# A change to a kernel

A Trainium2 kernel in raw Bass. Each change is traced through the code before it is run; then its result is given, and at the end why.

## The inputs

From the reference program:

~~~python
kernel_name = 'mk_early_fusion_d1_tok_img1024_r4_497c3c'
~~~

The reference program's inputs, by name, type and shape:

~~~text
x: float32 [64, 3, 224, 224]
txt: float32 [64, 32, 256]
L0_tok_W1: float32 [768, 256]
L0_tok_b1: float32 [256]
L0_tok_W2: float32 [256, 256]
L0_tok_b2: float32 [256]
L0_attn_ln1_w: float32 [256]
L0_attn_Wq: float32 [256, 256]
L0_attn_Wk: float32 [256, 256]
L0_attn_Wv: float32 [256, 256]
L0_attn_rel_bias: float32 [32, 16]
L0_attn_scale: float32 [16]
L0_attn_Wo: float32 [256, 256]
L0_attn_ln2_w: float32 [256]
L0_attn_W1: float32 [256, 1024]
L0_attn_W2: float32 [1024, 256]
L0_ffn_Wr: float32 [256, 8]
L0_ffn_W1: float32 [8, 256, 1024]
L0_ffn_b1: float32 [8, 1024]
L0_ffn_W2: float32 [8, 1024, 256]
L0_ffn_b2: float32 [8, 256]
~~~

## The kernel

This version passes the check below. Parts that the changes do not touch are left out, as marked.

~~~python
import concourse.bass as bass
from concourse import mybir
from contextlib import ExitStack
import numpy as np
def relative_bucket_runs(distances, buckets, max_distance):
    exact = buckets // 2
    n = np.arange(1, distances, dtype=np.int32)
    large = exact + (np.log(n.astype(np.float32) / np.float32(exact))
                     / np.float32(np.log(max_distance / exact)) * np.float32(buckets - exact)).astype(np.int32)
    bucket = np.where(n < exact, n, np.minimum(large, buckets - 1))
    runs = []
    for d, k in zip(n.tolist(), bucket.tolist()):
# ... lines 13 to 17 left out
class Chain:
    def __init__(self, eng, sem, wait_apart):
        self.wait_apart = wait_apart
        self.eng, self.sem, self.base, self.n, self.loops = eng, sem, 0, 0, []
    def step(self, ins, apart=False):
        ins.then_inc(self.sem, 1)
        self.n += 1
        value = self.base + self.n
        if apart and not isinstance(value, int):
            value = self.eng.snap(self.eng.to_reg(value))
            self.wait_apart()
        self.eng.wait_ge(self.sem, value)
    def enter(self, trip, steps):
        self.loops.append((self.base, self.n, steps))
        self.base, self.n = trip * steps + (self.base + self.n), 0
    def leave(self, trips):
        base, n, steps = self.loops.pop()
        assert self.n == steps, (self.n, steps)
        self.base, self.n = base, n + trips * steps
def early_fusion_kernel(nc, x, txt, tok_W1, tok_b1, tok_W2, tok_b2, ln1_w, Wq, Wk, Wv, rel_bias, scale, Wo,
                        ln2_w, W1, W2, Wr, fW1, fb1, fW2, fb2, out):
    F32, BF16, F16, I32, U32 = mybir.dt.float32, mybir.dt.bfloat16, mybir.dt.float16, mybir.dt.int32, mybir.dt.uint32
    ALU, ACT, AX = mybir.AluOpType, mybir.ActivationFunctionType, mybir.AxisListType
    B, C, IMG, _ = x.shape
    TXT, D = txt.shape[1], txt.shape[2]
    PS = 16
    GP = IMG // PS
    NP_ = GP * GP
    S = NP_ + TXT
    T = S // 2
# ... lines 48 to 51 left out
    W = NT * T
    NTILES = N // T
    H = scale.shape[0]
    HD = D // H
    HV = HD + 1
    HP = 64
    NBUCK = rel_bias.shape[0]
    KC = D // 128
    HID = W1.shape[1]
    MC = HID // 128
    NE = Wr.shape[1]
    CAP = max(4, -(-2 * N // NE))
    GROUPS = CAP // W
    SLOTC = CAP // T
    R = 128 // NE
    GT = NTILES // R
# ... lines 68 to 81 left out
    with ctx:
        def sb(name, shape, dt=F32, stack=ctx):
            return stack.enter_context(nc.sbuf_tensor(name, shape, dt))
        def sem(name):
            return ctx.enter_context(nc.semaphore(name))
        logits = sb("logits", [T, NTILES, NE])
        ident = sb("ident", [128, 128])
        group_ones = sb("group_ones", [128, 128])
        earlier_ones = sb("earlier_ones", [128, 128])
        diff = sb("diff", [128, 128], I32)
        difff = sb("difff", [128, 128])
        neg_half = sb("neg_half", [T, 128])
        ln_eps = sb("ln_eps", [T, 128])
        rms_eps = sb("rms_eps", [T, 128])
        tok_p = sb("tok_p", [T, 1])
        tok_pi = sb("tok_pi", [T, 1], I32)
        diff_low = sb("diff_low", [128, 128], I32)
# ... lines 99 to 104 stand in the diff
            return sb(name, shape, dt, p1)
        w1t = s1("w1t", [2 * KROW, HALF, D])
        w2t = s1("w2t", [128, KC, D])
        b1t = s1("b1t", [128, KC])
        b2t = s1("b2t", [T, D])
        wqkv = s1("wqkv", [128, KC, 3 * D])
        wo = s1("wo", [128, KC, D])
        w1m = s1("w1m", [128, KC, HID])
        w2m = s1("w2m", [128, MC, D])
# ... lines 114 to 159 left out
        def s2(name, shape, dt=F32):
            return sb(name, shape, dt)
# ... lines 162 to 175 left out
        need = s2("need", [128, 2])
        posi = s2("posi", [T, NTILES, NE], I32)
        posh = s2("posh", [T, NTILES, NE], I32)
        slot_a = s2("slot_a", [T, NE + 1, NTILES], BF16)
        slot_b = s2("slot_b", [T, NE + 1, NTILES], BF16)
        oh_b = [s2(f"oh_b{k}", [T, LT, T], BF16) for k in range(2)]
        oh_a = [s2(f"oh_a{k}", [T, LT, 2, SLOTC], BF16) for k in range(2)]
        eq_a = [s2(f"eq_a{k}", [T, LT, SLOTC], BF16) for k in range(2)]
        zero_w = s2("zero_w", [T, T], BF16)
        idx_t = s2("idx_t", [T, 32])
        idx_all = s2("idx_all", [T, (NE + 1) * 32], U32)
        idx_cur = [s2(f"idx_cur{k}", [T, NT], U32) for k in range(2)]
        we1 = [s2(f"we1_{k}", [128, KC, HID]) for k in range(2)]
# ... lines 189 to 196 stand in the diff
            return ctx.enter_context(nc.psum_tensor(name, shape, F32))
        G = [pb(f"G{k}", [128, 512]) for k in range(2)]
        SC = [pb(f"SC{k}", [128, 2, 512]) for k in range(2)]
        Y = [pb(f"Y{k}", [128, 512]) for k in range(2)]
        tok_in, qkv_in, weights_in, consts_in = sem("tok_in"), sem("qkv_in"), sem("weights_in"), sem("consts_in")
        pool_consts = sem("pool_consts")
        zrow_ready, rows_out, toeplitz_in = sem("zrow_ready"), sem("rows_out"), sem("toeplitz_in")
        table_diff, table_exp, setup_done = sem("table_diff"), sem("table_exp"), sem("setup_done")
        img_in = [sem(f"img_in{b}") for b in range(2)]
        text_in = sem("text_in")
        filled = [sem(f"filled{k}") for k in range(2)]
        evacuated = [sem(f"evacuated{k}") for k in range(2)]
        ln1_stats, ln1_scales, xs_done = sem("ln1_stats"), sem("ln1_scales"), sem("xs_done")
        qk_scaled, qk_high, qk_copied, qk_normed = sem("qk_scaled"), sem("qk_high"), sem("qk_copied"), sem("qk_normed")
        scores_done, exp_done, probs_done, pv_done, y_normed = (
            sem("scores_done"), sem("exp_done"), sem("probs_done"), sem("pv_done"), sem("y_normed"))
        h0_kept, xa_done = sem("h0_kept"), sem("xa_done")
        hy_done, y2_sums, r2_done = sem("hy_done"), sem("y2_sums"), sem("r2_done")
        ln2_stats, ln2_scales, xn2_done = sem("ln2_stats"), sem("ln2_scales"), sem("xn2_done")
        h1_stored, xn2_stored = sem("h1_stored"), sem("xn2_stored")
        dve_step, pool_step = sem("dve_step"), sem("pool_step")
        exps_done, score_ready, score_stored = sem("exps_done"), sem("score_ready"), sem("score_stored")
        shifted = sem("shifted")
        scoreT_filled, counts_ready, counts_summed = sem("scoreT_filled"), sem("counts_ready"), sem("counts_summed")
        offs_ready, offs_summed, pos_ready, posT_filled, pos_copied = (
            sem("offs_ready"), sem("offs_summed"), sem("pos_ready"), sem("posT_filled"), sem("pos_copied"))
        phase2_init = sem("phase2_init")
        onehot_ready, onehot_used, list_filled, list_done = (
            sem("onehot_ready"), sem("onehot_used"), sem("list_filled"), sem("list_done"))
        idx_ready = sem("idx_ready")
        gathered = [sem(f"gathered{k}") for k in range(2)]
        scattered = [sem(f"scattered{k}") for k in range(2)]
        expert_in = [sem(f"expert_in{k}") for k in range(2)]
        fb2_in = sem("fb2_in")
# ... lines 231 to 236 stand in the diff
            "qkv": ([("qk", 0), ("qk", 2), ("v", 0)], [("qk", 1), ("qk", 3), ("v", 1)]),
            "qkT": [("qkT", c) for c in range(H // 2)],
            "after": ([("yT", 1), ("wo", 0), ("y2T", 0)], [("yT", 0), ("wo", 1), ("y2T", 1)]),
            "router": [("x2T", 0), ("x2T", 1), ("rtT", 0), ("rt", 0)],
        }
        EARLY = 3
        w1_blocks = lambda k, lo, hi: [("w1", m) for m in range(lo, hi) if m % 2 == k]
        body = (
            [("tok2", 0)] + BANKED["after"][0] + w1_blocks(0, 0, EARLY) + BANKED["front"][0] + BANKED["qkv"][0]
            + w1_blocks(0, EARLY, MC) + [("w2", 0), ("w2", 1)] + BANKED["router"],
            [("yT", 0), ("tok2", 1)] + BANKED["after"][1][1:] + w1_blocks(1, 0, EARLY) + BANKED["front"][1]
            + w1_blocks(1, EARLY, EARLY + 1) + BANKED["qkv"][1] + w1_blocks(1, EARLY + 1, MC) + BANKED["qkT"],
# ... lines 249 to 257 left out
        class Part:
# ... lines 259 to 267 left out
            def bank(self, *key):
# ... lines 269 to 272 left out
            def wait_filled(self, eng, *key):
                eng.wait_ge(filled[self.bank(*key)], self.count(*key))
            def wait_evacuated(self, eng, *key):
                eng.wait_ge(evacuated[self.bank(*key)], self.count(*key))
            def wait_free(self, eng, *key):
                k = self.bank(*key)
                n = self.order[k].index(key)
                if self.kind != "first" or n >= 1:
                    eng.wait_ge(evacuated[k], self.base[k] + n)
# ... lines 282 to 285 left out
        def pe_block(part, key, ins):
            ins.then_inc(filled[part.bank(*key)], 1)
# ... lines 288 to 305 left out
        def pe_tok2(part, j, b):
# ... lines 307 to 314 left out
            for half in range(2):
                n = T if half == 0 else LASTP
                at = b * NP_ + half * T
# ... lines 318 to 355 left out
        def pe_scores(part, j, g, first):
# ... lines 357 to 361 left out
            for hh in range(2):
                lo = HP * hh
                rows = slice(lo, lo + HP)
# ... lines 365 to 399 left out
        def pe_w2(part, pieces):
            for n in pieces:
                b, t = n // 8, n // 4
                if n == 0:
                    for m in range(MC - 2, MC):
                        part.wait_evacuated(pe, "w1", m)
                if n % 8 == 0:
                    part.wait_free(pe, "w2", b)
                at = (t % 2) * D
# ... lines 409 to 418 left out
        for m, steps in ((0, {11: 2, 12: 1, 13: 2, 14: 2, 15: 1, 16: 3, 17: 1, 18: 2, 19: 1, 24: 1}),
                         (1, {26: 3, 27: 3, 28: 3, 29: 3, 30: 2, 31: 2})):
            at = 0
# ... lines 422 to 438 left out
        def pe_attention(part, j):
            first = part.kind == "first"
            w2 = (lambda lo: None) if first else (lambda lo: pe_w2(part, range(lo, lo + 2)))
# ... lines 442 to 489 left out
        def pe_rt(part):
            copied = part.count("rtT", 0)
            if not isinstance(copied, int):
                copied = pe.snap(pe.to_reg(copied))
                wait_apart(pe)
            pe.wait_ge(evacuated[part.bank("rtT", 0)], copied)
            for t in range(NT):
                last = pe.transpose(part.g("rt", 0)[0:T, t * NE:(t + 1) * NE], logitsT[:, t * T:(t + 1) * T],
                                    ident[0:NE, 0:NE])
            pe_block(part, ("rt", 0), last)
        G2 = [G[0], G[1], SC[0][:, 0, :], SC[0][:, 1, :]]
        BLK = {**{("w1", m): m for m in range(MC)}, ("w2", 0): MC, ("xT", 0): MC + 1, ("xT", 1): MC + 2,
# ... lines 502 to 507 stand in the diff
            return n * (NBLK // 4) + ((2 + BLK[key]) // 4 + 1)
        def wait_evacuated2(eng, n, key):
            eng.wait_ge(evacuated2[bank2(key)], count2(n, key) + 1)
        def wait_free2(eng, n, key):
            eng.wait_ge(evacuated2[bank2(key)], n * (NBLK // 4) + ((2 + BLK[key]) // 4 + 1))
        def wait_apart(eng):
            eng.wait_ge(pool_consts, 6)
        block = ctx.enter_context(nc.Block())
        @block.sync
        def _(sp):
            for half in range(2):
                for c in range(C):
                    src = tok_W1[c * PS * PS:(c + 1) * PS * PS, :].rearrange("(y x) d -> y x d", x=PS)
                    lo = half * KROW + c * PS
                    sp.dma_start(w1t[lo:lo + PS, :, :], src[:, half * HALF:(half + 1) * HALF, :]).then_inc(tok_in, 16)
            def load_images(j):
                for b in range(2):
                    for half in range(2):
                        for c in range(C):
                            lo = half * KROW + c * PS
                            src = x[2 * j + b] if isinstance(j, int) else x[bass.ds(2 * j + b, 1)].rearrange("o c y x -> (o c) y x")
                            src = src[c].rearrange("(g r) x -> r g x", r=PS)
                            n = IMG - half * HALF
                            dst = img[b][lo:lo + PS, :].rearrange("p (g x) -> p g x", x=IMG)
                            sp.dma_start(dst[:, :, 0:n], src[:, :, half * HALF:]).then_inc(img_in[b], 16)
            def load_text(j):
                if not (isinstance(j, int) and j == 0):
                    sp.wait_ge(h0_kept, j)
                    sp.wait_ge(xa_done, j)
                src = txt[2 * j:2 * j + 2] if isinstance(j, int) else txt[bass.ds(2 * j, 2)]
                sp.dma_start(h0[LASTP:T, 1:NT:2, :], src.rearrange("b s d -> s b d")).then_inc(text_in, 16)
            def store_h1(part, j):
                part.wait_evacuated(sp, "w2", 1)
                dst = out_rows[bass.ds(j * W, W)] if not isinstance(j, int) else out_rows[j * W:(j + 1) * W]
                sp.dma_start(dst.rearrange("(t p) d -> p t d", p=T), hy[:, :, :]).then_inc(h1_stored, 16)
            def store_xn2(j):
                sp.wait_ge(xn2_done, j + 2)
                dst = xd[bass.ds(j * W, W), 0:D] if not isinstance(j, int) else xd[j * W:(j + 1) * W, 0:D]
                sp.dma_start(dst.rearrange("(t p) d -> p t d", p=T), xn2[:, :, :]).then_inc(xn2_stored, 16)
            load_images(0)
            sp.dma_start(w2t[:, :, :], tok_W2.rearrange("(c p) n -> p c n", p=128)).then_inc(tok_in, 16)
            sp.dma_start(b2t[:, :], tok_b2.partition_broadcast(T)).then_inc(tok_in, 16)
            load_text(0)
            for k, src in enumerate((Wq, Wk, Wv)):
                sp.dma_start(wqkv[:, :, k * D:(k + 1) * D], src.rearrange("(c p) n -> p c n", p=128)).then_inc(qkv_in, 16)
            sp.wait_ge(zrow_ready, 1)
            pitch = 2 * S - 1 + T
            sp.dma_start(bass.AP(zrow_d, 0, [[T * pitch, H], [pitch + 1, T], [1, 2 * S - 1]]),
                         zrow[:, :].unsqueeze(1).to_broadcast([H, T, 2 * S - 1])).then_inc(rows_out, 16)
            sp.dma_start(mrow_d[:, :], mrow[:, :]).then_inc(rows_out, 16)
            sp.wait_ge(rows_out, 32)
            toep = lambda h, n: bass.AP(zrow_d, h * T * pitch + S - 1, [[pitch, T], [T * pitch, H // 2], [1, n]])
            mx = lambda h, o, n: bass.AP(mrow_d, h * S + o, [[0, T], [S, H // 2], [1, n]])
            for k in range(2):
                h = k * (H // 2)
                m = mtmp[k][:, 0:H // 2 * QW].rearrange("p (h q) -> p h q", q=QW)
                sp.dma_start(bias_t[:, h:h + H // 2, 0:S], toep(h, S)).then_inc(toeplitz_in, 16)
                sp.dma_start(bias_t[:, h:h + H // 2, S:QW], toep(h, T)).then_inc(toeplitz_in, 16)
                sp.dma_start(m[:, :, 0:S], mx(h, 0, S)).then_inc(toeplitz_in, 16)
                sp.dma_start(m[:, :, S:QW], mx(h, T, T)).then_inc(toeplitz_in, 16)
            for dst, src in ((wo, Wo), (w1m, W1), (w2m, W2), (wr, Wr)):
                sp.dma_start(dst[:, :, :], src.rearrange("(c p) n -> p c n", p=128)).then_inc(weights_in, 16)
            first = Part("first", 0)
            first.wait_filled(sp, "tok1", 1)
            load_images(1)
            load_text(1)
            first.wait_filled(sp, "next", 1)
            load_images(2)
            with sp.Fori(1, PAIRS - 2) as i:
                part = Part("body", i)
                load_text(i + 1)
                store_h1(part, i - 1)
                store_xn2(i - 1)
                part.wait_filled(sp, "next", 1)
                load_images(i + 2)
            load_text(PAIRS - 1)
            for i, kind in ((PAIRS - 2, "body"), (PAIRS - 1, "final"), (PAIRS, "last")):
# ... lines 585 to 601 stand in the diff
        @block.tensor
        def _(eng):
            pe.wait_ge(tok_in, 16 * (2 * C + 2))
            pe.wait_ge(pool_consts, 6)
            part = Part("first", 0)
            for m in range(KC):
# ... lines 608 to 637 left out
            for m in range(MC):
# ... lines 639 to 644 left out
            pe_rt(part)
            pe.wait_ge(score_ready, 2)
            for g in range(GT):
                last = pe.transpose(SC[1][:, g // 4, (g % 4) * T:(g % 4 + 1) * T], by_group[:, g, :],
                                    ident[0:T, 0:T])
            last.then_inc(scoreT_filled, 1)
# ... lines 651 to 656 stand in the diff
            pe.wait_ge(offs_ready, 1)
            pe.matmul(Y[1][:, 3:4], earlier_ones[:, :], cnt[:, 3:4], start=True, stop=True).then_inc(offs_summed, 1)
            pe.wait_ge(pos_ready, 1)
            for g in range(GT):
                last = pe.transpose(SC[1][0:T, g // 4, (g % 4) * 128:(g % 4 + 1) * 128], rank[:, g * T:(g + 1) * T],
                                    ident[:, :])
            last.then_inc(posT_filled, 1)
            def clear_list():
                pe.matmul(Y[0][0:T, 0:2 * SLOTC], zero_w[:, :], iota_b[:, 0:2 * SLOTC],
                          start=True, stop=False, skip_group_check=True)
            def list_part(k, n):
                pe.wait_ge(onehot_ready, n + 1)
                for t in range(LT):
                    last = pe.matmul(Y[0][0:T, 0:2 * SLOTC], oh_b[k][:, t, :],
# ... lines 671 to 673 left out
            def row_transposes(k, banks):
                for c in range(KC):
                    for t in range(NT):
                        last = pe.transpose(G2[banks[c]][:, t * T:(t + 1) * T], xg[k][:, t, c * 128:(c + 1) * 128],
                                            ident[0:T, 0:T])
                    last.then_inc(filled2[banks[c]], 1)
            def w1_block(eb, n, m):
# ... lines 681 to 688 stand in the diff
                for m in range(MC // 2):
                    w1_block(eb, n, m)
# ... lines 691 to 698 stand in the diff
                        for c in range(KC):
                            wait_free2(pe, n, ("xT", c))
                        row_transposes(1 - k, [bank2(("xT", c)) for c in range(KC)])
                    key = ("w2", b)
                    wait_free2(pe, n, key)
# ... lines 704 to 712 stand in the diff
            pe.wait_ge(onehot_ready, 1)
            clear_list()
            for p in range(GROUPS):
                list_part(p % 2, p)
            pe.wait_ge(gathered[0], 16 * NT)
            row_transposes(0, [0, 1])
            for c in range(KC):
                pe.wait_ge(evacuated2[c], 2)
# ... lines 721 to 727 stand in the diff
                        for k in range(2):
                            group(eb, e * (GROUPS // 2) + q, k)
        act = nc.scalar
        def act_evacuate(part, key, dst, cols=W):
            part.wait_filled(act, *key)
            act.copy(dst, part.g(*key)[0:dst.shape[0], 0:cols]).then_inc(evacuated[part.bank(*key)], 1)
        @block.scalar
        def _(eng):
            with nc.allow_non_contiguous_dma(reason="small vectors of weights"):
                act.dma_start(relb[:, :], rel_bias.rearrange("k h -> h k")).then_inc(consts_in, 16)
                act.dma_start(sc_col[:, :], scale.rearrange("(h o) -> h o", o=1)).then_inc(consts_in, 16)
                act.dma_start(sc_bc[:, :], scale.partition_broadcast(T)).then_inc(consts_in, 16)
# ... lines 740 to 742 left out
                for e in range(NE):
                    act.dma_start(fb1c[:, e, :], fb1[e].rearrange("(m p) -> p m", p=128)).then_inc(consts_in, 16)
            def qkT_evacuate(eng, part, c):
                part.wait_filled(eng, "qkT", c)
                eng.copy(qkT[:, c, :, :].rearrange("p s w -> p (s w)"),
                         part.g("qkT", c)[:, 0:W].bitcast(F16)).then_inc(evacuated[part.bank("qkT", c)], 1)
            def silu(part, key):
                part.wait_filled(act, *key)
                act.activation(hid[:, key[1], :], part.g(*key)[:, 0:2 * NP_], ACT.Silu,
                               bias=b1t[:, key[1]:key[1] + 1]).then_inc(evacuated[part.bank(*key)], 1)
# ... lines 753 to 755 left out
            def queries_keys(part, j):
# ... lines 757 to 760 left out
                for b in range(2):
                    part.wait_filled(act, "v", b)
                    src = part.g("v", b)[0:T, :].rearrange("p (t h d) -> p t h d", t=2, d=HD)
                    act.copy(v1[:, 2 * b:2 * b + 2, :, 0:HD], src).then_inc(evacuated[part.bank("v", b)], 1)
            def high_parts(j, tiles):
                for t in tiles:
                    act.wait_ge(qk_scaled, NT * j + (t + 1))
                    src = qkraw[:, t, :].rearrange("p (h d) -> p h d", d=HD)
                    act.copy(qkp[:, t, :, 0:HD], src).then_inc(qk_high, 1)
            def exps(part, j):
                first = part.kind == "first"
                qkT_evacuate(act, part, 0)
                for g in range(NG):
# ... lines 774 to 776 left out
                    act.activation(p0[g % 2][:, :, :], SC[g % 2][0:T, :, 0:QW], ACT.Exp).then_inc(exp_done, 1)
# ... lines 778 to 784 left out
            def squares(part):
                for b in range(2):
                    part.wait_evacuated(act, "wo", b)
                    for half in range(2):
                        t = 2 * b + half
                        last = act.activation(junk[:, t, :], y2[:, t, :], ACT.Square, scale=D ** -0.5,
                                              accum_out=ss2[:, t:t + 1])
# ... lines 792 to 795 left out
            def relu(part, ms):
                for m in ms:
                    part.wait_filled(act, "w1", m)
                    act.activation(hT[:, m, :], part.g("w1", m)[:, 0:W], ACT.Relu).then_inc(evacuated[part.bank("w1", m)], 1)
# ... lines 800 to 814 left out
            def iteration(part, i):
# ... lines 816 to 824 left out
                relu(part, [MC - 2])
                high_parts(i, range(3, NT))
                relu(part, [MC - 1])
                exps(part, i)
            with eng.Fori(1, PAIRS - 1) as i:
# ... lines 830 to 832 left out
            yT_evacuate(part)
            y2_transposed(part)
            squares(part)
            relu(part, range(4))
            for c in range(KC):
# ... lines 838 to 857 stand in the diff
            chain = Chain(dve, dve_step, lambda: wait_apart(dve))
            step = chain.step
            dve.wait_ge(pool_consts, 6)
            dve.tensor_scalar(diff_low[:, :], diff[:, :], NE - 1, None, ALU.bitwise_and)
            step(dve.tensor_scalar(difff[:, :], diff[:, :], 128.0, None, ALU.is_gt))
            step(dve.tensor_scalar(group_ones[:, :], diff_low[:, :], 0.0, None, ALU.is_equal))
            dve.tensor_tensor(earlier_ones[:, :], difff[:, :], group_ones[:, :], ALU.mult)
# ... lines 865 to 907 left out
            def evacuate(part, key, dst, cols=W):
                part.wait_filled(dve, *key)
                dve.tensor_copy(dst, part.g(*key)[0:dst.shape[0], 0:cols]).then_inc(evacuated[part.bank(*key)], 1)
# ... lines 911 to 917 left out
            def front_a(part, j, first):
                if not first:
                    dve.wait_ge(h0_kept, j)
                for b in range(2):
                    part.wait_filled(dve, "tok2", b)
                    dve.tensor_tensor(h0[:, 2 * b, :], part.g("tok2", b)[0:T, 0:D], b2t[:, :], ALU.add)
                    dve.tensor_tensor(h0[0:LASTP, 2 * b + 1, :], part.g("tok2", b)[0:LASTP, D:2 * D],
                                      b2t[0:LASTP, :], ALU.add).then_inc(evacuated[part.bank("tok2", b)], 1)
# ... lines 926 to 942 left out
            def qk_norm(part, j):
# ... lines 944 to 963 left out
                for t in range(NT):
                    dve.wait_ge(qk_high, NT * j + (t + 1))
                    for s, at in ((0, HD), (H, 2 * HD)):
                        src = qkraw[:, t, s * HD:(s + H) * HD].rearrange("p (h d) -> p h d", d=HD)
# ... lines 968 to 986 left out
            def relu(part, ms):
                for m in ms:
                    part.wait_filled(dve, "w1", m)
                    dve.tensor_scalar(hT[:, m, :], part.g("w1", m)[:, 0:W], 0.0, None,
                                      ALU.max).then_inc(evacuated[part.bank("w1", m)], 1)
            def mlp_out(part, j, b):
                dve.wait_ge(r2_done, j + 1)
                dve.wait_ge(hy_done, 2 * (j + 1))
                part.wait_filled(dve, "w2", b)
                for half in range(2):
                    t = 2 * b + half
                    last = dve.scalar_tensor_tensor(hy[:, t, :], part.g("w2", b)[0:T, half * D:(half + 1) * D],
                                                    r2[:, t:t + 1], hy[:, t, :], ALU.mult, ALU.add)
                last.then_inc(evacuated[part.bank("w2", b)], 1)
                if b == 1:
                    part.wait_evacuated(dve, "w2", b)
# ... lines 1003 to 1012 left out
            def router_out(part, j):
                part.wait_filled(dve, "rt", 0)
                at = NT * j
                dst = logits[:, at:at + NT, :] if isinstance(j, int) else logits[:, bass.ds(at, NT), :]
                dve.tensor_copy(dst, part.g("rt", 0)[0:T, 0:NT * NE].rearrange(
                    "p (t e) -> p t e", e=NE)).then_inc(evacuated[part.bank("rt", 0)], 1)
            def tail(part, j):
                for b in range(2):
                    part.wait_filled(dve, "wo", b)
                    dve.tensor_tensor(y2[:, 2 * b:2 * b + 2, :], part.g("wo", b)[0:T, :].rearrange("p (t d) -> p t d", d=D),
                                      xa[:, 2 * b:2 * b + 2, :], ALU.add).then_inc(evacuated[part.bank("wo", b)], 1)
            def masked_probs(part, j):
                first = part.kind == "first"
                qkT_evacuate(part, 1)
                for g in range(NG):
# ... lines 1028 to 1031 left out
                    dve.tensor_tensor(pm[g % 2][:, :, :], p0[g % 2][:, :, :], bias_t[:, 2 * pair:2 * pair + 2, :],
                                      ALU.mult).then_inc(probs_done, 1)
# ... lines 1034 to 1068 left out
            relu(part, range(4, MC))
# ... lines 1070 to 1073 left out
            router_out(part, j)
            part.wait_evacuated(dve, "rt", 0)
            dve.wait_ge(h1_stored, 16 * (PAIRS + 1))
            dve.wait_ge(xn2_stored, 16 * (PAIRS + 1))
            dve.reduce_max(smax[:, :], logits[:, :, :], AX.X).then_inc(phase2_init, 1)
            dve.wait_ge(phase2_init, 1)
# ... lines 1080 to 1085 stand in the diff
            step(dve.memset(zero_w[:, :], 0.0))
            step(dve.tensor_copy(biti[:, :], bitv[:, :]))
            dve.wait_ge(exps_done, 1)
            step(dve.reduce_sum(smax[:, :], score[:, :, :], AX.X))
            step(dve.reciprocal(smax[:, :], smax[:, :]))
            dve.tensor_tensor(score[:, :, :], score[:, :, :], smax[:, :].unsqueeze(2).to_broadcast([T, NTILES, NE]),
                              ALU.mult).then_inc(score_ready, 1)
# ... lines 1093 to 1099 left out
            with eng.Fori(0, 30) as k:
                chain.enter(k, 5)
                step(dve.tensor_tensor(cand[:, :], thr[:, :], biti[:, :], ALU.bitwise_or))
                dve.tensor_scalar(hit[:, :], scoreT[:, :], cand[:, :].bitcast(F32), None, ALU.is_ge, ALU.add,
                                  accum_out=cnt[:, 0:1]).then_inc(counts_ready, 1)
# ... lines 1105 to 1112 left out
            dve.tensor_scalar(equal[:, :], scoreT[:, :], tf, None, ALU.is_equal, ALU.add,
                              accum_out=cnt[:, 2:3]).then_inc(counts_ready, 1)
# ... lines 1115 to 1120 left out
            dve.scalar_tensor_tensor(above[:, :], above[:, :], 0.0, hit[:, :], ALU.add, ALU.add,
                                     accum_out=cnt[:, 3:4]).then_inc(offs_ready, 1)
# ... lines 1123 to 1126 left out
            dve.tensor_scalar(rank[:, :], rank[:, :], -1.0, None, ALU.add).then_inc(pos_ready, 1)
            dve.wait_ge(posT_filled, 1)
            for k in range(2):
                src = SC[1][0:T, k, :].rearrange("p (g r e) -> p g r e", g=GT // 2, e=NE)
# ... lines 1131 to 1139 left out
            def onehots(k, n, tile_at, wait=True):
# ... lines 1141 to 1143 left out
                as_ = flat_a[:, bass.ds(n * LT, LT)].unsqueeze(2).to_broadcast([T, LT, SLOTC])
                ts = iota_b[:, bass.ds(tile_at, LT)].unsqueeze(2).to_broadcast([T, LT, SLOTC])
                dve.tensor_tensor(oh_b[k][:, :, :], bs, iota_b[:, 0:T].unsqueeze(1).to_broadcast([T, LT, T]), ALU.is_equal)
                step(dve.tensor_tensor(eq_a[k][:, :, :], as_, iota_b[:, 0:SLOTC].unsqueeze(1).to_broadcast([T, LT, SLOTC]),
                                       ALU.is_equal))
                dve.tensor_scalar(oh_a[k][:, :, 0, :], eq_a[k][:, :, :], tok_p[:, 0:1], None, ALU.mult)
                dve.tensor_tensor(oh_a[k][:, :, 1, :], eq_a[k][:, :, :], ts, ALU.mult).then_inc(onehot_ready, 1)
            def close_list(e):
                dve.wait_ge(onehot_used, (e + 1) * GROUPS)
                step(dve.tensor_scalar(idx_t[:, :], Y[0][0:T, SLOTC:2 * SLOTC], float(T), None, ALU.mult))
                dst = idx_all[:, bass.ds(e * SLOTC, SLOTC)]
                dve.tensor_tensor(dst, idx_t[:, :], Y[0][0:T, 0:SLOTC], ALU.add).then_inc(list_done, 1)
# ... lines 1156 to 1175 stand in the diff
                        last = dve.tensor_scalar(contrib[k][:, t, :], biased[:, half, :],
                                                 xg[k][:, t, bass.ds(e + D, 1)], None, ALU.mult)
                    if b == 1:
# ... lines 1179 to 1197 stand in the diff
            chain = Chain(pool, pool_step, lambda: wait_apart(pool))
            step = chain.step
            for s in (xn2_stored, h1_stored):
# ... lines 1201 to 1206 stand in the diff
            step(pool.memset(first_col[:, :], 0.0))
            pool.memset(first_col[:, 0:1], 1.0).then_inc(pool_consts, 1)
            pool.memset(ln_eps[:, :], LN_EPS)
            pool.memset(rms_eps[:, :], RMS_EPS)
            pool.memset(neg_half[:, :], -0.5).then_inc(pool_consts, 1)
# ... lines 1212 to 1215 left out
            def rsqrt(dst, src, n):
                return pool.tensor_tensor(dst, src, neg_half[0:T, 0:n], ALU.pow)
            def first_norm(j):
# ... lines 1219 to 1225 left out
                pool.tensor_tensor(lt[:, 5, :], lt[:, 4, :], lt[:, 1, :], ALU.mult).then_inc(ln1_scales, 1)
            def residuals(part, j):
                pool.wait_ge(h1_stored, 16 * (j + 1))
                pool.wait_ge(xn2_done, j + 1)
                for b in range(2):
                    part.wait_evacuated(pool, "wo", b)
                    ts = slice(2 * b, 2 * b + 2)
                    pool.tensor_tensor(hy[:, ts, :], y2[:, ts, :], h0_copy[:, ts, :], ALU.add).then_inc(hy_done, 1)
# ... lines 1234 to 1243 left out
            def high_parts_again(j):
                for t in range(NT):
# ... lines 1246 to 1250 left out
                    src = qkraw[:, t, 0:D].rearrange("p (h d) -> p h d", d=HD)
# ... lines 1252 to 1271 left out
            def gather(n, k):
                step(pool.tensor_copy(idx_cur[k][:, :], idx_all[:, bass.ds(n * NT, NT)]), apart=True)
                for t in range(NT):
                    pool.indirect_dma_start(
                        out=xg[k][:, t, :], out_offset=None, in_=xd[:, :],
                        in_offset=bass.IndirectOffsetOnAxis(ap=idx_cur[k][:, t:t + 1], axis=0)).then_inc(gathered[k], 16)
            def scatter(n, k):
# ... lines 1279 to 1284 left out
                for t in range(NT):
                    pool.indirect_dma_start(
                        out=out_rows, out_offset=bass.IndirectOffsetOnAxis(ap=idx_cur[k][:, t:t + 1], axis=0),
                        in_=contrib[k][:, t, :], in_offset=None, compute_op=ALU.add).then_inc(scattered[k], 16)
            def group(half_n, k):
                n = half_n * 2 + k
                pool.wait_ge(contrib_done, n + 1)
                before = (half_n + k) * (16 * NT)
                if not isinstance(before, int) or before:
                    pool.wait_ge(scattered[1 - k], before)
                gather(n + 1, 1 - k)
                scatter(n, k)
            def expert(e, first):
# ... lines 1298 to 1311 left out
                half_n = e * (GROUPS // 2) + (GROUPS // 2 - 1)
# ... lines 1313 to 1343 left out
    for i, (shape, dtype) in enumerate(_OUTS):
# ... lines 1345 to 1349 left out
~~~

## The check

Each version is built for the chip and then run in the instruction-level simulator with its race detector on. The run must end, and the outputs must be finite and agree with the reference within bounds. A version can fail by a data race, a semaphore race, a deadlock, NaN or inf, wrong values, a read of memory that it has not written, or a refusal by the build. The simulator fills memory that was never written with NaN and refuses most reads of bytes that still belong to an earlier tile.

## Change 1, to the kernel above

~~~diff
--- before.py
+++ after.py
@@ -99,6 +99,7 @@
         iota_i = sb("iota_i", [T, 128], I32)
         iota_b = sb("iota_b", [T, 128], BF16)
         first_col = sb("first_col", [T, T])
+        all_ones = sb("all_ones", [128, 128])
         fb1c = sb("fb1c", [128, NE, MC])
         p1 = ExitStack()
         def s1(name, shape, dt=F32):
@@ -189,8 +190,17 @@
         we2 = [s2(f"we2_{k}", [128, MC, D]) for k in range(2)]
         fb2b = s2("fb2b", [T, NE, D])
         xg = [s2(f"xg{k}", [T, NT, XW]) for k in range(2)]
-        xgT = s2("xgT", [128, KC, W])
+        xgT = s2("xgT", [128, 2, KC, W], F16)
         hTe = s2("hTe", [128, MC, W])
+        hTs = s2("hTs", [128, 2, MC, W], F16)
+        ws1 = [s2(f"ws1_{k}", [128, 2, KC, HID], F16) for k in range(2)]
+        ws2 = [s2(f"ws2_{k}", [128, 2, MC, D], F16) for k in range(2)]
+        sumsq = s2("sumsq", [128, 3, NE])
+        b1sq = s2("b1sq", [128, NE, MC])
+        norms = s2("norms", [128, 3, NE])
+        half_exp = s2("half_exp", [128, 3, NE], I32)
+        scales = s2("scales", [128, 3, NE], I32)
+        unscales = s2("unscales", [128, 4, NE], I32)
         biased = s2("biased", [T, 2, D])
         contrib = [s2(f"contrib{k}", [T, NT, D]) for k in range(2)]
         def pb(name, shape):
@@ -231,6 +241,9 @@
         filled2 = [sem(f"filled2_{k}") for k in range(4)]
         evacuated2 = [sem(f"evacuated2_{k}") for k in range(4)]
         contrib_done = sem("contrib_done")
+        squares_done, norms_summed, scales_ready = sem("squares_done"), sem("norms_summed"), sem("scales_ready")
+        split_high, split_done = sem("split_high"), sem("split_done")
+        h_high, h_split, x_high = sem("h_high"), sem("h_split"), sem("x_high")
         QKV = [("qk", 0), ("qk", 1), ("qk", 2), ("qk", 3), ("v", 0), ("v", 1)]
         BANKED = {
             "front": ([("xsT", 1)], [("xsT", 0)]),
@@ -502,6 +515,19 @@
                ("w2", 1): MC + 3}
         NBLK = len(BLK)
         assert NBLK % 4 == 0
+        PARTS = ((0, 0), (0, 1), (1, 0))
+        LOADS = NE // 2 * 32
+        PIECES = 8
+        def piece(buffers, p):
+            flat = buffers[p // 4].rearrange("p a b -> p (a b)")
+            n = flat.shape[1] // 4
+            return flat[:, (p % 4) * n:(p % 4 + 1) * n]
+        def split_pieces(eb, part, p):
+            return piece((ws1[eb][:, part, :, :], ws2[eb][:, part, :, :]), p)
+        def scale_at(tensor, kind, e, rows=128):
+            flat = tensor[0:rows, :, :].rearrange("p k e -> p (k e)").bitcast(F32)
+            at = e + kind * NE
+            return flat[:, at:at + 1] if isinstance(at, int) else flat[:, bass.ds(at, 1)]
         def bank2(key):
             return (2 + BLK[key]) % 4
         def count2(n, key):
@@ -585,17 +611,24 @@
                 store_h1(Part(kind, i), i - 1)
                 store_xn2(i - 1)
             sp.wait_ge(phase2_init, 1)
+            def load_expert(e):
+                src = min(e, NE - 1)
+                sp.dma_start(we1[e % 2][:, :, :], fW1[src].rearrange("(c p) n -> p c n", p=128)).then_inc(expert_in[e % 2], 16)
+                sp.dma_start(we2[e % 2][:, :, :], fW2[src].rearrange("(c p) n -> p c n", p=128)).then_inc(expert_in[e % 2], 16)
             for e in range(2):
-                sp.dma_start(we1[e][:, :, :], fW1[e].rearrange("(c p) n -> p c n", p=128)).then_inc(expert_in[e], 16)
-                sp.dma_start(we2[e][:, :, :], fW2[e].rearrange("(c p) n -> p c n", p=128)).then_inc(expert_in[e], 16)
+                load_expert(e)
             sp.dma_start(fb2b[:, :, :], fb2.partition_broadcast(T)).then_inc(fb2_in, 16)
             sp.wait_ge(score_ready, 1)
             sp.dma_start(xd[:, D:XW].rearrange("(t p) e -> p t e", p=T), score[:, :, :]).then_inc(score_stored, 16)
             for e in range(2, NE):
-                n = (e - 2) * GROUPS + GROUPS - 1
-                sp.wait_ge(filled2[bank2(("w2", 1))], count2(n, ("w2", 1)))
-                sp.dma_start(we1[e % 2][:, :, :], fW1[e].rearrange("(c p) n -> p c n", p=128)).then_inc(expert_in[e % 2], 16)
-                sp.dma_start(we2[e % 2][:, :, :], fW2[e].rearrange("(c p) n -> p c n", p=128)).then_inc(expert_in[e % 2], 16)
+                sp.wait_ge(squares_done, 2 * (e - 1))
+                load_expert(e)
+            for e in range(2):
+                sp.wait_ge(squares_done, 2 * (NE - 1 + e))
+                load_expert(e)
+            for e in range(2, NE + 1):
+                sp.wait_ge(split_done, PIECES * (e - 1))
+                load_expert(e)
             sp.wait_ge(h1_stored, 16 * (PAIRS + 1))
             sp.wait_ge(xn2_stored, 16 * (PAIRS + 1))
             sp.wait_ge(score_stored, 16)
@@ -651,6 +684,9 @@
             with eng.Fori(0, 30) as k:
                 pe.wait_ge(counts_ready, k + 1)
                 pe.matmul(Y[1][:, 0:1], group_ones[:, :], cnt[:, 0:1], start=True, stop=True).then_inc(counts_summed, 1)
+            pe.wait_ge(squares_done, 2 * NE)
+            pe.matmul(Y[1][:, 8:8 + 3 * NE], all_ones[:, :], sumsq[:, :, :].rearrange("p k e -> p (k e)"),
+                      start=True, stop=True).then_inc(norms_summed, 1)
             pe.wait_ge(counts_ready, 31)
             pe.matmul(Y[1][:, 1:2], group_ones[:, :], cnt[:, 1:2], start=True, stop=True)
             pe.matmul(Y[1][:, 2:3], earlier_ones[:, :], cnt[:, 2:3], start=True, stop=True).then_inc(offs_summed, 1)
@@ -681,8 +717,9 @@
                 key = ("w1", m)
                 wait_free2(pe, n, key)
                 for c in range(KC):
-                    last = pe.matmul(G2[bank2(key)][:, 0:W], we1[eb][:, c, m * 128:(m + 1) * 128], xgT[:, c, :],
-                                     start=c == 0, stop=c == KC - 1)
+                    for i, (wp, xp) in enumerate(PARTS):
+                        last = pe.matmul(G2[bank2(key)][:, 0:W], ws1[eb][:, wp, c, m * 128:(m + 1) * 128], xgT[:, xp, c, :],
+                                         start=c == 0 and i == 0, stop=c == KC - 1 and i == len(PARTS) - 1)
                 last.then_inc(filled2[bank2(key)], 1)
             def group(eb, half_n, k):
                 n = half_n * 2 + k
@@ -691,8 +728,7 @@
                 list_part(k, n + GROUPS)
                 for m in range(MC // 2, MC):
                     w1_block(eb, n, m)
-                for m in range(MC - 4, MC):
-                    wait_evacuated2(pe, n, ("w1", m))
+                pe.wait_ge(h_split, (n + 2) * MC)
                 for b in range(2):
                     if b == 1:
                         pe.wait_ge(gathered[1 - k], (half_n + (1 + k)) * (16 * NT))
@@ -704,9 +740,10 @@
                     for half in range(2):
                         t = 2 * b + half
                         for m in range(MC):
-                            last = pe.matmul(G2[bank2(key)][0:T, half * D:(half + 1) * D],
-                                             hTe[:, m, t * T:(t + 1) * T], we2[eb][:, m, :],
-                                             start=m == 0, stop=m == MC - 1)
+                            for i, (hp, wp) in enumerate(PARTS):
+                                last = pe.matmul(G2[bank2(key)][0:T, half * D:(half + 1) * D],
+                                                 hTs[:, hp, m, t * T:(t + 1) * T], ws2[eb][:, wp, m, :],
+                                                 start=m == 0 and i == 0, stop=m == MC - 1 and i == len(PARTS) - 1)
                     last.then_inc(filled2[bank2(key)], 1)
                 for c in range(KC):
                     wait_evacuated2(pe, n, ("xT", c))
@@ -721,7 +758,7 @@
             with eng.Fori(0, NE // 2) as E:
                 for eb in range(2):
                     e = E * 2 + eb
-                    pe.wait_ge(expert_in[eb], (E + 1) * 32)
+                    pe.wait_ge(split_done, (e + 1) * PIECES)
                     pe.wait_ge(list_done, e + 1)
                     clear_list()
                     with eng.Fori(0, GROUPS // 2) as q:
@@ -838,20 +875,55 @@
                 x2_transposed(part, c)
             act.wait_ge(shifted, 1)
             act.activation(score[:, :, :], score[:, :, :], ACT.Exp).then_inc(exps_done, 1)
-            act.wait_ge(filled2[0], 1)
-            act.copy(xgT[:, 0, :], G2[0][:, 0:W]).then_inc(evacuated2[0], 1)
-            with eng.Fori(0, NE) as e:
-                with eng.Fori(0, GROUPS) as g:
-                    n = e * GROUPS + g
-                    for m in range(MC):
-                        key = ("w1", m)
-                        act.wait_ge(filled2[bank2(key)], count2(n, key))
-                        bias = fb1c[:, :, :].rearrange("p e m -> p (e m)")[:, bass.ds(e * MC + m, 1)]
-                        act.activation(hTe[:, m, :], G2[bank2(key)][:, 0:W], ACT.Gelu,
-                                       bias=bias).then_inc(evacuated2[bank2(key)], 1)
-                    key = ("xT", 0)
+            for e in range(NE):
+                act.wait_ge(expert_in[e % 2], 32 * (e // 2 + 1))
+                for k, w in enumerate((we1, we2)):
+                    if e or k:
+                        act.wait_ge(squares_done, 2 * e + k)
+                    src = w[e % 2][:, :, :].rearrange("p a b -> p (a b)")
+                    act.activation(hTe[:, :, :].rearrange("p m w -> p (m w)")[:, 0:src.shape[1]], src, ACT.Square,
+                                   accum_out=sumsq[:, k, e:e + 1]).then_inc(squares_done, 1)
+            def split_piece(eb, e, p):
+                act.activation(split_pieces(eb, 0, p), piece((we1[eb][:, :, :], we2[eb][:, :, :]), p), ACT.Identity,
+                               scale=scale_at(scales, p // 4, e)).then_inc(split_high, 1)
+            act.wait_ge(scales_ready, 1)
+            act.wait_ge(expert_in[0], LOADS + 32)
+            for p in range(PIECES):
+                split_piece(0, 0, p)
+            for c in range(KC):
+                act.wait_ge(filled2[c], 1)
+                act.copy(xgT[:, 0, c, :], G2[c][:, 0:W]).then_inc(x_high, 1)
+            def group(e, n, split):
+                def high(m):
+                    key = ("w1", m)
+                    copied = act.snap(act.to_reg(count2(n, key) + 1))
+                    wait_apart(act)
+                    act.wait_ge(evacuated2[bank2(key)], copied)
+                    act.activation(hTs[:, 0, m, :], hTe[:, m, :], ACT.Identity,
+                                   scale=scale_at(scales, 2, e)).then_inc(h_high, 1)
+                act.wait_ge(h_split, (n + 1) * MC)
+                for m in range(MC):
+                    key = ("w1", m)
                     act.wait_ge(filled2[bank2(key)], count2(n, key))
-                    act.copy(xgT[:, 0, :], G2[bank2(key)][:, 0:W]).then_inc(evacuated2[bank2(key)], 1)
+                    bias = fb1c[:, :, :].rearrange("p e m -> p (e m)")[:, bass.ds(e * MC + m, 1)]
+                    act.activation(hTe[:, m, :], G2[bank2(key)][:, 0:W], ACT.Gelu, bias=bias,
+                                   scale=scale_at(unscales, 0, e)).then_inc(evacuated2[bank2(key)], 1)
+                    if m:
+                        high(m - 1)
+                    if split is not None:
+                        split_piece(split, e + 1, m)
+                high(MC - 1)
+                for c in range(KC):
+                    key = ("xT", c)
+                    act.wait_ge(filled2[bank2(key)], count2(n, key))
+                    act.copy(xgT[:, 0, c, :], G2[bank2(key)][:, 0:W]).then_inc(x_high, 1)
+            with eng.Fori(0, NE // 2) as E:
+                for eb in range(2):
+                    e = E * 2 + eb
+                    with eng.Fori(0, GROUPS - 1) as g:
+                        group(e, e * GROUPS + g, None)
+                    act.wait_ge(expert_in[1 - eb], (E + (1 + eb)) * 32 + LOADS)
+                    group(e, e * GROUPS + (GROUPS - 1), 1 - eb)
         dve = nc.vector
         @block.vector
         def _(eng):
@@ -1080,6 +1152,9 @@
             dve.tensor_tensor(score[:, :, :], logits[:, :, :], smax[:, :].unsqueeze(2).to_broadcast([T, NTILES, NE]),
                               ALU.subtract).then_inc(shifted, 1)
             dve.memset(bitv[:, :], float(1 << 29))
+            step(dve.tensor_tensor(b1sq[:, :, :], fb1c[:, :, :], fb1c[:, :, :], ALU.mult))
+            dve.reduce_sum(sumsq[:, 2, :], b1sq[:, :, :], AX.X)
+            dve.memset(all_ones[:, :], 1.0)
             dve.memset(thr[:, :], 0)
             dve.memset(slot_a[:, NE, :], 0.0)
             dve.memset(slot_b[:, NE, :], -1.0)
@@ -1156,20 +1231,51 @@
             for p in range(GROUPS):
                 onehots(p % 2, p, p * LT, wait=p >= 2)
             close_list(0)
-            dve.wait_ge(filled2[1], 1)
-            dve.tensor_copy(xgT[:, 1, :], G2[1][:, 0:W]).then_inc(evacuated2[1], 1)
+            dve.wait_ge(norms_summed, 1)
+            step(dve.tensor_copy(norms[:, :, :], Y[1][:, 8:8 + 3 * NE].rearrange("p (k e) -> p k e", e=NE)))
+            step(dve.tensor_scalar(norms[:, 2, :], norms[:, 2, :], 2.0, None, ALU.mult))
+            step(dve.scalar_tensor_tensor(norms[:, 2, :], norms[:, 0, :], 512.0, norms[:, 2, :], ALU.mult, ALU.add))
+            step(dve.tensor_scalar(half_exp[:, :, :], norms[:, :, :].bitcast(I32), 23, None, ALU.arith_shift_right))
+            step(dve.tensor_scalar(half_exp[:, :, :], half_exp[:, :, :], 1.0, None, ALU.add))
+            step(dve.tensor_scalar(half_exp[:, :, :], half_exp[:, :, :], 1, None, ALU.arith_shift_right))
+            step(dve.tensor_scalar(scales[:, :, :], half_exp[:, :, :], -float(1 << 23), float(204 << 23), ALU.mult, ALU.add))
+            step(dve.tensor_scalar(unscales[:, 0:3, :], half_exp[:, :, :], float(1 << 23), float(50 << 23), ALU.mult, ALU.add))
+            dve.tensor_tensor(unscales[:, 3, :].bitcast(F32), unscales[:, 1, :].bitcast(F32),
+                              unscales[:, 2, :].bitcast(F32), ALU.mult).then_inc(scales_ready, 1)
+            dve.wait_ge(scales_ready, 1)
+            def split_low(eb, e, p):
+                dve.wait_ge(split_high, e * PIECES + (p + 1))
+                dve.scalar_tensor_tensor(split_pieces(eb, 1, p), piece((we1[eb][:, :, :], we2[eb][:, :, :]), p), scale_at(scales, p // 4, e),
+                                         split_pieces(eb, 0, p), ALU.mult, ALU.subtract).then_inc(split_done, 1)
+            def x_low(c, bank, n):
+                dve.wait_ge(x_high, n * KC + (c + 1))
+                dve.tensor_tensor(xgT[:, 1, c, :], G2[bank][:, 0:W], xgT[:, 0, c, :],
+                                  ALU.subtract).then_inc(evacuated2[bank], 1)
+            for p in range(PIECES):
+                split_low(0, 0, p)
+            for c in range(KC):
+                x_low(c, c, 0)
             dve.wait_ge(fb2_in, 16)
-            def group(e, half_n, k, q, last_of_expert):
+            def group(e, eb, half_n, k, q, last_of_expert):
                 n = half_n * 2 + k
+                def h_low(m):
+                    dve.wait_ge(h_high, n * MC + (m + 1))
+                    dve.scalar_tensor_tensor(hTs[:, 1, m, :], hTe[:, m, :], scale_at(scales, 2, e), hTs[:, 0, m, :],
+                                             ALU.mult, ALU.subtract).then_inc(h_split, 1)
+                    if last_of_expert:
+                        split_low(1 - eb, e + 1, m)
                 onehots(k, n + GROUPS, (q * 2 + k) * LT)
+                for m in range(MC):
+                    h_low(m)
                 if last_of_expert:
                     close_list(e + 1)
                 for b in range(2):
                     key = ("w2", b)
                     dve.wait_ge(filled2[bank2(key)], count2(n, key))
                     bias = fb2b[:, :, :].rearrange("p e d -> p (e d)")[:, bass.ds(e * D, D)]
-                    dve.tensor_tensor(biased[:, :, :], G2[bank2(key)][0:T, :].rearrange("p (t d) -> p t d", d=D),
-                                      bias.unsqueeze(1).to_broadcast([T, 2, D]), ALU.add).then_inc(evacuated2[bank2(key)], 1)
+                    dve.scalar_tensor_tensor(biased[:, :, :], G2[bank2(key)][0:T, :].rearrange("p (t d) -> p t d", d=D),
+                                             scale_at(unscales, 3, e, T), bias.unsqueeze(1).to_broadcast([T, 2, D]),
+                                             ALU.mult, ALU.add).then_inc(evacuated2[bank2(key)], 1)
                     wait_evacuated2(dve, n, key)
                     for half in range(2):
                         t = 2 * b + half
@@ -1179,19 +1285,20 @@
                         last.then_inc(contrib_done, 1)
                     else:
                         step(last)
-                        key = ("xT", 1)
-                        dve.wait_ge(filled2[bank2(key)], count2(n, key))
-                        dve.tensor_copy(xgT[:, 1, :], G2[bank2(key)][:, 0:W]).then_inc(evacuated2[bank2(key)], 1)
-            with eng.Fori(0, NE) as e:
-                chain.enter(e, 2 * GROUPS + 1)
-                with eng.Fori(0, GROUPS // 2 - 1) as q:
-                    chain.enter(q, 4)
+                        for c in range(KC):
+                            x_low(c, bank2(("xT", c)), n + 1)
+            with eng.Fori(0, NE // 2) as E:
+                chain.enter(E, 2 * (2 * GROUPS + 1))
+                for eb in range(2):
+                    e = E * 2 + eb
+                    with eng.Fori(0, GROUPS // 2 - 1) as q:
+                        chain.enter(q, 4)
+                        for k in range(2):
+                            group(e, eb, e * (GROUPS // 2) + q, k, q, False)
+                    chain.leave(GROUPS // 2 - 1)
                     for k in range(2):
-                        group(e, e * (GROUPS // 2) + q, k, q, False)
-                chain.leave(GROUPS // 2 - 1)
-                for k in range(2):
-                    group(e, e * (GROUPS // 2) + (GROUPS // 2 - 1), k, GROUPS // 2 - 1, k == 1)
-            chain.leave(NE)
+                        group(e, eb, e * (GROUPS // 2) + (GROUPS // 2 - 1), k, GROUPS // 2 - 1, k == 1)
+            chain.leave(NE // 2)
         pool = nc.gpsimd
         @block.gpsimd
         def _(eng):
@@ -1201,6 +1308,7 @@
                 pool.sem_inc(s, 16)
             for s in (xn2_done, contrib_done, *evacuated2):
                 pool.sem_inc(s, 1)
+            pool.sem_inc(h_split, MC)
             step(pool.memset(ident[:, :], 0.0))
             pool.affine_select(out=ident[:, :], in_=ident[:, :], compare_op=ALU.not_equal, fill=1.0, base=0,
                                pattern=[[-1, 128]], channel_multiplier=1).then_inc(pool_consts, 1)
~~~

### Trace

1. Hunks in order.
 - Adds `all_ones`, outside the `p1` stack.
 - `xgT` becomes F16 with two parts; adds `hTs`, `ws1`, `ws2`, `sumsq`, `b1sq`, `norms`, `half_exp`, `scales`, `unscales`.
 - Adds eight semaphores and the helpers `piece`, `split_pieces`, `scale_at`.
 - SP: every expert is loaded twice, plus a dummy load NE.
 - PE: a norms matmul into `Y[1][:, 8:8 + 3 * NE]`; three-product matmuls; waits on `h_split` and `split_done`.
 - ACT: Square sums, weight splits, `high(m)`, both xT copies.
 - DVE: `b1sq`, `all_ones`, scale arithmetic, `split_low`, `x_low`, `h_low`, unscaled w2 output; loop by expert pairs.
 - Pool: `sem_inc(h_split, MC)`.

2. Sizes. `BLK` holds MC + 4 keys with xT 0 and 1, so KC = 2. `PIECES = 8` is indexed by `m`, so MC = 8, D = 256, HID = 1024, NBLK = 12. `idx_t` has 32 columns, so SLOTC = 32 and GROUPS = 8 with W = 4T. This gives NTILES = 16·NE and GT = NE²/8. GT = 8 for the two halves of `SC[1]` fits NE = 8. The total space cannot be formed from the printed lines.

3. Does a load overwrite weights still being read? First pass: expert e waits `squares_done` 2(e−1). For e = 2 that is 2, both squares of expert 0. Second pass: e = 0 waits 14 and e = 1 waits 16, the last readers of buffers 0 and 1. Then e = 2 waits `split_done` 8, and e = 8 waits 56, experts 0..6 split. `split_done` is incremented by DVE after it waited for ACT's `split_high`, so both readers are covered.

4. Do the ACT waits match those loads? LOADS = 128. The first split waits `expert_in[0]` 160, the fifth load there. At E = 0, eb = 0 buffer 1 needs 32 + 128 = 160, which is expert 1. At eb = 1 buffer 0 needs 192, expert 2. At E = 3, eb = 1 it needs 5·32 + 128 = 288, the dummy load. All counts are met exactly.

5. Can the dummy split leave its tensor or overflow? `scale_at(scales, 0, 8)` is index 8, and kind 1 is index 16; 24 exist. The factors belong to neighbouring kinds, but each is about 2^13 over a norm, while weight elements are far below their norm. F16 has room, and nobody consumes the result.

6. Scale arithmetic. With exponent field E, `half_exp` is h = (E + 1) >> 1. `scales` holds exponent 204 − h, which is 2^(77−h); `unscales` holds h + 50, which is 2^(h−77), its inverse. Every integer is a small multiple of 2^23, exact in fp32. The row-norm bound 512·‖W‖² + 2‖b‖² matches x rows of square norm 256. `unscales[:, 3]` removes both the w2 and the h factors, and Gelu removes the w1 factor before its bias. Values are consistent.

7. Group 0, then 1. ACT waits `h_split` ≥ 8, given by Pool; Gelu m; `high(m-1)` after its own evacuation count; DVE `h_low` waits `h_high` m + 1. PE waits (0 + 2)·8 = 16, Pool's 8 plus DVE's 8. In group 1 ACT needs 16, so `hTe` is rewritten only after DVE read it. `hTs` is rewritten only after a w1 fill of group 1, which PE issues after group 0's w2; matmuls complete in order. No hazard is left there.

8. xT: ACT copies, increments `x_high`; DVE reads the same bank after that wait and alone increments `evacuated2`. Initially PE waits 2 = Pool's 1 + DVE's 1. Counts per bank stay 3 per group. No collision between ACT and DVE.

9. Chain counts: each group steps twice, `close_list` once; 2·8 + 1 = 17 per expert, 34 per pair, equal to `chain.enter(E, 2 * (2 * GROUPS + 1))`. Deadlock: DVE issues `onehots` before `h_low`, so PE's `list_part` can pass; the split of expert e + 1 needs loads gated by the squares or by earlier splits. No cycle appears.

10. The norms matmul. Writers of its inputs: `sumsq` kinds 0 and 1 by ACT under `squares_done` 16; kind 2 and `all_ones` by DVE before the counting loop, ordered by `counts_ready`. `fb1c` for DVE rests on a consts wait in omitted lines.

11. What orders its destination? The bank is `Y[1]`. In the loop PE waits `counts_ready` k + 1, writes `Y[1][:, 0:1]` and increments `counts_summed`. That column is the only printed home of the total, so DVE must read it after `counts_summed`; the reading lines are omitted. For k = 0 to 28 the next PE write into this bank waits for the next `counts_ready`, after DVE's read.

12. After k = 29 the old code waited `pe.wait_ge(counts_ready, 31)` before touching `Y[1]`. The new code inserts `pe.wait_ge(squares_done, 2 * NE)` and the matmul in front of it. `squares_done` comes from ACT, gated by `expert_in`, and the loads are gated by `score_ready` and `squares_done`. None of these depends on DVE's last loop read.

13. Is a different column enough? Columns 8 to 31 and column 0 lie in one 2 KiB bank, all partitions. The Trainium skill's PSUM page says a TensorE write and a VectorE read in the same bank and quadrant collide even at disjoint columns, with no arbitration. Sixteen Squares over about 16 MiB of loads can well end within thirty counting rounds. PE then issues the norms matmul directly behind the k = 29 one, just as DVE is released to read. If the squares end late the two may miss each other in time, yet no semaphore orders them.

14. DVE's later read of columns 8 on follows `norms_summed` and is after the last `Y[1]` write was waited for, so that access closes.

15. Weighing: counts, scales and buffers close. The one open place is the norms matmul against the last count read in bank `Y[1]`, unordered and probably simultaneous. The forecast is a PSUM bank conflict; the doubt is timing, the omitted read line, and how strictly banks are checked.

Verdict before the run: it fails with a data race (chance of passing: 36 in 100).

### Result

The version failed with a data race.

~~~text
PsumBankConflict: PSUM bank conflict (core 0): DVE READ(Y1) and the earlier PE WRITE(Y1) both use PSUM bank 7, partitions 0-31, and nothing orders them: the earlier instruction is PE instruction #12071 and engine DVE is only synchronized with PE instructions through #12070.
Prior Instruction I-1901 :  PE Matmult wait:S[squares_done]>=16 out=[dt.float32@Y1_set+8:[[512, 128], [1, 24]]] in=[dt.float32@sumsq_set:[[24, 128], [1, 24]], dt.float32@all_ones_set:[[128, 128], [1, 128]]] start_tensor_calc=True stop_tensor_calc=True tile_size=(128, 128) tile_position=(0, 0)  update:S[norms_summed]++1
Current Instruction I-4987 : DVE TensorScalarPtr wait:S[counts_summed]>=R[DVE_tmp_4984] out=[dt.int32@kept_set:[[1, 128], [1, 1]]] in=[dt.float32@Y1_set:[[512, 128], [1, 1]], 3648, dt.float32@bitv_set:[[1, 128], [1, 1]]] op0=AluOpType.is_ge reverse0=False op1=AluOpType.mult reverse1=False apply_transpose=False is_tensor_scalar_addr=False is_scalar_tensor_tensor=False is_tensor_tensor_scan=False negate_second_output=False  update:S[dve_step]++1
~~~

## Trying a fix

Steps 11 to 13 found this fault: PE's norms matmul waits only `squares_done` >= 16, while DVE's `kept` read of `Y1` column 0 is synchronized through PE #12070, not #12071. Both use bank 7; `counts_ready` 31 must precede that write.

~~~diff
--- before.py
+++ after.py
@@ -685,8 +685,8 @@
                 pe.wait_ge(counts_ready, k + 1)
                 pe.matmul(Y[1][:, 0:1], group_ones[:, :], cnt[:, 0:1], start=True, stop=True).then_inc(counts_summed, 1)
+            pe.wait_ge(counts_ready, 31)
             pe.wait_ge(squares_done, 2 * NE)
             pe.matmul(Y[1][:, 8:8 + 3 * NE], all_ones[:, :], sumsq[:, :, :].rearrange("p k e -> p (k e)"),
                       start=True, stop=True).then_inc(norms_summed, 1)
-            pe.wait_ge(counts_ready, 31)
             pe.matmul(Y[1][:, 1:2], group_ones[:, :], cnt[:, 1:2], start=True, stop=True)
             pe.matmul(Y[1][:, 2:3], earlier_ones[:, :], cnt[:, 2:3], start=True, stop=True).then_inc(offs_summed, 1)
~~~

Count 31 comes from DVE after its last loop read, so the norms write follows that read. DVE's later reads of columns 1 and 2 likely wait `offs_summed`, which PE raises after the norms matmul. No count or allocation changes, and the squares do not need the offsets, so no cycle forms. The remaining risk is a second fault in the splits or expert loop, which the first run never reached. Chance of passing: 80 in 100.

The patched version passed the check.

The run confirms that waiting for `counts_ready` 31 before the norms matmul orders the bank, and that no second fault shows in the simulator; the patched version was not run on a chip. The patch cures the fault. It gives up only issuing the norms matmul ahead of count 31; the two matmuls behind it already waited for `squares_done`. The forecast's later column reads waiting on `offs_summed` are a guess at left-out lines.

## Why change 1 failed

The deciding rule is that accesses by two engines to one PSUM bank and quadrant need an order, even at disjoint columns. The checker applies it, and the Trainium skill's PSUM page states it for the chip. Before the change, `pe.wait_ge(counts_ready, 31)` stood before the next `Y[1]` write after the loop.

On a chip an overlap in time would raise `PSUM_COLLISION` and give wrong data (not run).

The trace in hindsight. Steps 11 to 13 decided it, and they hold. The recount agrees: NE = 8 fits the message's 24 columns, the `expert_in` waits of 160, 192 and 288 match the loads, and a pair of experts makes 34 chain steps. The message settles the left-out read of step 11: DVE reads column 0 after `counts_summed`. It also settles step 15's doubt about how strictly banks are checked. Step 10's wait for `fb1c` rests on left-out lines; the patched version keeps that code and passed. How close the two accesses fall in time, in step 13, remains an estimate.

To carry over. When a matmul is inserted into a PSUM bank and quadrant that another engine also accesses, check that it is ordered after that engine's earlier accesses there and before its later ones, even if the columns differ. A wait on a third engine gives the first order only if that engine had waited for those accesses, directly or through other engines; otherwise something else must give it, as `counts_ready` 31 does beside `squares_done` here.
